# A change to a kernel

A Trainium2 kernel in raw Bass. Each change is traced through the code before it is run; then its result is given, and at the end why.

## The inputs

The reference program's inputs, by name, type and shape:

~~~text
L0_attn_x: float32 [2, 512, 256]
L0_attn_w_qkv: float32 [768, 256]
L0_attn_w_out: float32 [256, 256]
L0_ffn_Wg: float32 [16, 256]
L0_ffn_W1: float32 [16, 176, 256]
L0_ffn_W3: float32 [16, 176, 256]
L0_ffn_W2: float32 [16, 256, 176]
L0_ffn_Ws1: float32 [352, 256]
L0_ffn_Ws3: float32 [352, 256]
L0_ffn_Ws2: float32 [256, 352]
L0_c: float32 [2, 256]
L0_wmod: float32 [256, 1536]
L1_attn_Wq: float32 [256, 256]
L1_attn_bq: float32 [256]
L1_attn_Wk: float32 [16, 256]
L1_attn_bk: float32 [16]
L1_attn_Wv: float32 [16, 256]
L1_attn_bv: float32 [16]
L1_attn_Wo: float32 [256, 256]
L1_attn_bo: float32 [256]
L1_ffn_w12: float32 [8, 256, 256]
L1_ffn_w3: float32 [8, 256, 128]
L1_ffn_router_w: float32 [8, 256]
L1_ffn_expert_bias: float32 [8]
L1_ffn_sw1: float32 [1024, 256]
L1_ffn_sw2: float32 [1024, 256]
L1_ffn_sw3: float32 [256, 1024]
L1_c: float32 [2, 256]
L1_wmod: float32 [256, 1536]
~~~

## The kernel

This version passes the check below. Parts that the changes do not touch are left out, as marked.

~~~python
from contextlib import ExitStack
import numpy as np
import concourse.bass as bass
from concourse import mybir
F32 = mybir.dt.float32
F32R = mybir.dt.float32r
I32 = mybir.dt.int32
ACT = mybir.ActivationFunctionType
ALU = mybir.AluOpType
X = mybir.AxisListType.X
P = 128
B, S, D = 2, 512, 256
KC = D // P
NT = S // P
H, DH = 16, 16
UNITS = B * H
WIN = 64
KEYS0 = P + WIN
NEG = -2.0 ** 100
EPS = 1e-5
SCALE = DH ** -0.5
VW = 2 * DH
# ... lines 23 to 29 stand in the diff
SLOTS = 4
QUADS = UNITS // SLOTS
BQ = QUADS // B
WIDTH1 = [2 * P, 2 * P, 3 * P, 4 * P]
BANK1 = [(0, 0), (0, 2 * P), (1, 0), (2, 0)]
ORDER1 = [0, 1, 3, 2]
SPAN1 = sum((NT - kb) * P for kb in range(NT))
START1 = {kb: sum((NT - j) * P for j in ORDER1[:i]) for i, kb in enumerate(ORDER1)}
O_BANK = [6, 7]
SPAN0 = NT * KEYS0
# ... lines 40 to 53 left out
def build(nc, io, out):
    ctx = ExitStack()
    with ctx:
# ... lines 57 to 60 left out
        PS = ctx.enter_context(nc.psum_tensor("PS", [P, 8, 512], F32))
        q_scr = [nc.dram_tensor(f"q{l}_scr", [UNITS, ROWSM, S], F32, kind="Internal").ap() for l in range(2)]
        k0_scr = nc.dram_tensor("k0_scr", [UNITS, 2, DH, S], F32, kind="Internal").ap()
        k1_scr = nc.dram_tensor("k1_scr", [B, 2, DH, S], F32, kind="Internal").ap()
        x = sb("x", [P, B, NT, D])
        ident = sb("ident", [P, P])
        identR = sb("identR", [P, P], F32R)
        maskR = sb("maskR", [P, 5 * KEYS0 + 3 * P], F32R)
        mask0 = [maskR[:, 0:2 * KEYS0], maskR[:, KEYS0:3 * KEYS0]]
        mask0T = maskR[:, 3 * KEYS0:5 * KEYS0]
        mask1 = maskR[:, 5 * KEYS0:5 * KEYS0 + 2 * P]
# ... lines 72 to 119 left out
        nmx = sb("nmx", [P, UNITS * NT])
        mxT = [sb(f"mxT_{n}", [H * NT, B, P], F32R) for n in ("hi", "lo")]
# ... lines 122 to 163 left out
        modT_taken = sem("modT_taken")
# ... lines 165 to 175 left out
        qhi = sem("qhi")
        qlo = sem("qlo")
        v_taken = sem("v_taken")
        v1_taken = sem("v1_taken")
# ... lines 180 to 182 left out
        scr1_written = sem("scr1_written")
        k1_loaded = sem("k1_loaded")
# ... lines 185 to 196 left out
        at = []
        for l in range(2):
            at.append({n: sem(f"at{l}_{n}") for n in (
                "qk0", "qk1", "qk2", "qk3", "qm", "s", "mxd", "mt", "mhi", "mlo", "mw0", "mw1", "st", "p", "vs", "o", "oe",
                "rd", "on", "od", "oz", "oh", "ol")})
        ff = []
        for l in range(2):
            ff.append({n: sem(f"ff{l}_{n}") for n in (
                "w0", "w1", "hi_w", "split", "g", "u", "silu", "gu", "hid", "hi", "lo", "w2",
# ... lines 206 to 211 stand in the diff
        def store_maxima(eng, l, b):
            for part, done in ((0, "mhi"), (1, "mlo")):
                eng.wait_ge(at[l][done], b + 1)
                eng.dma_start(q_scr[l][b * H:(b + 1) * H, ROWS + part, :].rearrange("u (t q) -> u t q", q=P),
                              mxT[part][:, b, :].bitcast(F32)).then_inc(at[l][f"mw{b}"], 16)
        @block.sync
        def _(sp):
            def load(name, dst, src):
                sp.dma_start(dst, src).then_inc(loaded[name], 16)
            load("ct", ct[:, :, :, :], io["ct"])
            for b in range(B):
                load(f"x{b}", x[:, b, :, :], io["x"][b * S:(b + 1) * S, :].rearrange("(t p) d -> p t d", p=P))
            w0 = io["wmod0"].rearrange("(k p) n -> p k n", p=P)
            load("wmod0a", wmod[0][:, :, 0:2 * D], w0[:, :, 0:2 * D])
            load("ident", ident[:, :], io["ident"])
# ... lines 227 to 241 left out
            for n, (name, w) in enumerate((("wout0", OC), ("wq1", KC), ("wout1", OC))):
                if n:
                    sp.wait_ge(split, n)
                else:
                    sp.wait_ge(wqkv_ready, 1)
                load(name, w_flat[:, 0:w, :], io[name].rearrange("k p n -> p k n"))
            for b in range(B):
                for i, m in enumerate(ORDER0[b]):
                    u = b * H + 8 * (m % 2)
                    for part, done in ((0, qhi), (1, qlo)):
                        sp.wait_ge(done, 4 * b + i + 1)
                        src = qkR[part][:, m, :].bitcast(F32)
                        if m >= 2:
                            sp.dma_start(k0_scr[u:u + 8, part, :, :], src).then_inc(scr0_written[m], 16)
                        else:
                            for row in (2 * part, 2 * part + 1):
                                sp.dma_start(q_scr[0][u:u + 8, row * DH:(row + 1) * DH, :], src)\
                                    .then_inc(scr0_written[m], 16)
            def load_keys_major(l, u):
                s = u % SLOTS
                if u >= SLOTS:
                    sp.wait_ge(at[l]["st"], u - 3)
                sp.dma_start(qk[s][0:ROWSM, 0:S].bitcast(F32), q_scr[l][u, :, :]).then_inc(at[l][f"qk{s}"], 16)
                if l == 0:
                    rows = k0_scr[u, :, :, :].rearrange("r d t -> (r d) t")
                    for half in range(2):
                        sp.dma_start(qk[s][half * ROWS // 2:(half + 1) * ROWS // 2, S + WIN:].bitcast(F32), rows)\
                            .then_inc(at[l][f"qk{s}"], 16)
            def load_attention(l):
                for b in range(B):
                    sp.wait_ge(at[l][f"mw{b}"], 16 * 2)
                    for u in range(b * H, (b + 1) * H):
                        load_keys_major(l, u)
            store_maxima(sp, 0, 0)
            sp.wait_ge(consts, CONSTS)
            for m in range(4):
                sp.wait_ge(scr0_written[m], 16 * (4, 2)[m // 2] * B)
            load_attention(0)
            def load_ffn(l, p, s, i):
                if not (isinstance(p, int) and p == 0):
                    sp.wait_ge(ff[l]["split"], 2 * p + s - 1)
                sp.dma_start(fw[s][:, :], io[f"ffn{l}"][bass.ds(i, 1), :, :].rearrange("a p n -> (a p) n"))\
                    .then_inc(ff[l][f"w{s}"], 16)
            def load_ffn_all(l):
                for s in range(2):
                    load_ffn(l, 0, s, s)
                with sp.Fori(1, TILES[l] // 2) as p:
# ... lines 289 to 293 left out
            for b in range(B):
                for part, done in ((0, qhi), (1, qlo)):
                    sp.wait_ge(done, 4 * B + 3 * b + 3)
                    for c in range(KC):
                        u = b * H + 8 * c
                        for row in (2 * part, 2 * part + 1):
# ... lines 300 to 307 stand in the diff
            store_maxima(sp, 1, 0)
            sp.wait_ge(at[0]["st"], UNITS)
            load_attention(1)
            load_ffn_all(1)
            for b in range(B):
                for i in range(2):
                    sp.wait_ge(x_new, 2 * B * 3 + 2 * b + i + 1)
                    rows = slice(b * S + i * S // 2, b * S + (i + 1) * S // 2)
                    sp.dma_start(out[rows, :].rearrange("(t p) d -> p t d", p=P), x[:, b, 2 * i:2 * i + 2, :])\
                        .then_inc(out_written, 16)
            sp.wait_ge(out_written, 16 * 2 * B)
        @block.gpsimd
        def _(pool):
# ... lines 321 to 328 left out
            pool.wait_ge(loaded["ident"], 16)
            nc.gpsimd.tensor_copy(identR[:, :], ident[:, :]).then_inc(consts, 1)
            pool.wait_ge(loaded["mask"], 16)
            for to, (start, end) in ((0, (0, 2)), (2, (1, 3)), (4, (2, 5))):
                nc.gpsimd.tensor_copy(maskR[:, to * KEYS0:(to + end - start) * KEYS0],
                                      mask_raw[:, start * KEYS0:end * KEYS0]).then_inc(consts, 1)
# ... lines 335 to 339 left out
            for i, rows in enumerate([k1[ROWS:ROWSM, :, :]] + [t[ROWS:ROWSM, S + WIN:] for t in qk]):
# ... lines 341 to 343 left out
            for name, pair, raw in (("wout0", wout[0], w_flat[:, 0:OC, :]), ("wq1", wq1, w_flat[:, 0:KC, :]),
# ... lines 345 to 347 left out
                nc.gpsimd.tensor_tensor(pair[1][:, :, :], raw, pair[0][:, :, :].bitcast(F32), ALU.subtract)\
                    .then_inc(split, 1)
            def ge(s, value):
                if not (isinstance(value, int) and value <= 0):
                    pool.wait_ge(s, value)
            def take_values(g):
                if g >= 2:
                    pool.wait_ge(at[0]["o"], g - 1)
                for s in range(SLOTS):
                    nc.gpsimd.tensor_tensor(Vs[SLOTS * (g % 2) + s][:, :, 0:DH], V[:, :, SLOTS * g + s, :],
                                            zeroR[:, 0:NT * DH].bitcast(F32).rearrange("p (t d) -> p t d", d=DH), ALU.add)\
                        .then_inc(at[0]["vs"], 1)
            def out_low(l, g):
                pool.wait_ge(at[l]["oh"], g + 1)
                b, c = g // BQ, g % BQ
                nc.gpsimd.tensor_tensor(oT[b][1][:, c, :], oN, oT[b][0][:, c, :].bitcast(F32), ALU.subtract)\
                    .then_inc(at[l]["ol"], 1)
# ... lines 365 to 400 left out
        def _(pe):
            def ge(s, value):
                if not (isinstance(value, int) and value <= 0):
                    pe.wait_ge(s, value)
# ... lines 405 to 412 left out
            def shifts(l, j, bank):
                col = (0, 1, 3, 4)[j // 2] * D + (j % 2) * P
# ... lines 415 to 434 left out
            def gates(l):
                pe.wait_ge(scb_done, l + 1)
                if l == 0:
                    pe.wait_ge(loaded["wmod0b"], 16)
                    pe.wait_ge(v_taken, 2 * B)
                for g in range(2):
                    for b in range(B):
                        col = (2, 5)[g] * D
                        for k in range(KC):
                            ins = nc.tensor.matmul(PS[:, GATE_BANK[l] + g, b * D:(b + 1) * D],
                                                   scb[:, k * B + b, :],
                                                   wmod[l][:, k, col:col + D], start=k == 0, stop=k == KC - 1)
                ins.then_inc(mod_ps, 1)
            def norm_transposes(n):
                for b in range(B):
                    pe.wait_ge(xn_ready[b], n + 1)
                    if n == 0:
                        pe.wait_ge(loaded["ident"], 16)
                    if n == 2 and b == 0:
                        pe.wait_ge(gate_taken, 4)
                    if b == 1 and n < 3:
                        pe.wait_ge((modT_taken, modT_taken, shifts1_taken)[n], (1, 2, 1)[n])
# ... lines 457 to 463 left out
            def project0(b, m):
# ... lines 465 to 471 left out
                bank = BANK0[b][m]
                if m < 4:
                    product(PS[:, bank, :], lambda a, c: wqkv[a][:, c, m * P:(m + 1) * P],
                            lambda a, c: hR[a][:, c, b, :], KC).then_inc(proj, 1)
                    return
                for j in range(2):
                    t = 2 * (m - 4) + j
                    ins = product(PS[:, bank, j * D:(j + 1) * D], lambda a, c: hR[a][:, c, b, t * P:(t + 1) * P],
# ... lines 480 to 482 left out
            def project1(b, m):
# ... lines 484 to 491 left out
                bank = BANKS1[b][m]
                if m < 2:
                    ins = product(PS[:, bank, :], lambda a, c: wq1[a][:, c, m * P:(m + 1) * P],
                                  lambda a, c: hR[a][:, c, b, :], KC)
                elif m == 2:
                    for c in range(KC):
                        ins = nc.tensor.matmul(PS[:, bank, :], wkv1[:, c, 0:P], hF[:, c, b, :],
                                               start=c == 0, stop=c == KC - 1)
                else:
                    for t in range(NT):
                        for c in range(KC):
                            ins = nc.tensor.matmul(PS[:, bank, t * DH:(t + 1) * DH], hF[:, c, b, t * P:(t + 1) * P],
                                                   wkv1[:, c, P:], start=c == 0, stop=c == KC - 1)
                ins.then_inc(proj, 1)
# ... lines 506 to 518 stand in the diff
                                               k[:, t * P - before:(t + 1) * P], start=False, stop=True,
                                               skip_group_check=True)
# ... lines 521 to 530 stand in the diff
                    ins = nc.tensor.matmul(PS[:, bank, col + qt * P:col + WIDTH1[qt]], identR[:, :],
                                           mask1[:, 0:diagonal], start=False, stop=True, skip_group_check=True)
                    if qt:
                        ins.then_inc(a["s"], 1)
# ... lines 535 to 543 stand in the diff
                if l == 0:
# ... lines 545 to 575 stand in the diff
                                               qk[s][:, kb * P:kb * P + KEYS0], start=False, stop=True,
                                               skip_group_check=True)
                    ins.then_inc(a["st"], 1)
# ... lines 579 to 585 stand in the diff
                                           skip_group_check=True)
                ins.then_inc(a["st"], 1)
            def values(l, g):
                a = at[l]
                if g >= 2:
                    pe.wait_ge(a["oe"], g - 1)
                if l == 0:
                    pe.wait_ge(a["vs"], SLOTS * (g + 1))
                pe.wait_ge(a["p"], SLOTS * (g + 1))
                for kb in range(NT):
                    for s in range(SLOTS):
                        slot = SLOTS * (g % 2) + s
                        if l == 0:
                            col, n = kb * KEYS0, min(KEYS0, S - kb * P)
                            v = Vs[slot][:, kb, :]
                        else:
                            col, n = START1[kb], S - kb * P
                            v = V1[:, kb, g // BQ, :]
                        ins = nc.tensor.matmul(PS[s * VW:(s + 1) * VW, O_BANK[g % 2], kb * P:kb * P + n], v,
                                               probs[l][slot][:, col:col + n],
                                               start=kb == 0, stop=kb == NT - 1, skip_group_check=True,
                                               tile_position=(0, s * VW))
                ins.then_inc(a["o"], 1)
            def project_out(l, b, chunks, first, tiles=range(NT)):
                for t in tiles:
                    dst = PS[:, Y_BANK[b] + t // 2, (t % 2) * D:(t % 2 + 1) * D]
                    for c in chunks:
                        for i, (a, w) in enumerate(PASSES):
                            start = first and c == chunks[0] and i == 0
                            ins = nc.tensor.matmul(dst, oT[b][a][:, c, t * P:(t + 1) * P], wout[l][w][:, c, :],
                                                   start=start, stop=c == OC - 1 and i == len(PASSES) - 1,
                                                   skip_group_check=not first)
# ... lines 618 to 639 stand in the diff
                project_out(l, 0, range(OC), True, (0,))
            def next0(*ms):
                return [lambda m=m: project0(1, m) for m in ms]
            for m in range(6):
# ... lines 644 to 646 left out
            def out_projection(l):
                zero(*range(Y_BANK[1], Y_BANK[1] + 2))
                project_out(l, 0, range(OC), True, range(1, NT))
                pe.wait_ge(at[l]["ol"], QUADS - 1)
                project_out(l, 1, range(OC - 1), False)
                pe.wait_ge(at[l]["ol"], QUADS)
# ... lines 653 to 664 left out
            def combine_rows(l):
                pe.wait_ge(cp_ready, l + 1)
                for b in range(B):
                    for t in range(NT):
                        ins = nc.tensor.transpose(PS[0:SELK, 6 + b, t * P:(t + 1) * P], cparts[:, b, t, :], ident[:, :])
# ... lines 670 to 678 left out
            def zero(*banks):
                for bank in banks:
                    nc.tensor.matmul(PS[:, bank, :], zeroR[:, :], maskR[:, 0:S], start=True, stop=True)
            def ffn(l):
# ... lines 683 to 739 left out
                with pe.Fori(2, TILES[l] // 2) as p:
# ... lines 741 to 754 left out
            ffn(0)
            shifts1()
            gates(1)
            norm_transposes(2)
# ... lines 759 to 765 stand in the diff
            zero(0, 1, 2, 3)
            logits(1)
            ffn(1)
        @block.scalar
        def _(act):
            def ge(s, value):
                if not (isinstance(value, int) and value <= 0):
                    act.wait_ge(s, value)
            act.wait_ge(loaded["ct"], 16)
            nc.scalar.activation(sc[:, :, :, :], ct[:, :, :, :], ACT.Silu).then_inc(sc_done, 1)
            def gates(l):
                act.wait_ge(mod_ps, (3, 5)[l])
                bank = GATE_BANK[l]
                for g in range(2):
                    nc.scalar.activation(gate[:, l, g, :, :].rearrange("p b d -> p (b d)"), PS[:, bank + g, :],
                                         ACT.Copy, scale=2.0).then_inc(gate_taken, 1)
            def norm(n):
# ... lines 783 to 788 left out
                for b in range(B):
                    if b:
                        act.wait_ge(xt_ready, 2 * n + 2)
                        act.wait_ge(modT_taken, (1, 2, 4, 4)[n])
# ... lines 793 to 796 left out
                    for c in range(KC):
                        act.wait_ge(h_ready[b], 2 * n + c + 1)
                        nc.scalar.activation(hR[0][:, c, b, :], hF[:, c, b, :], ACT.Copy).then_inc(hi_ready, 1)
            act.wait_ge(loaded["wqkv"], 16)
            nc.scalar.activation(wqkv[0][:, :, :], w_raw[:, :, :], ACT.Copy).then_inc(wqkv_high, 1)
            norm(0)
            def mask_q(l, b, g, s):
                a = at[l]
                u = 4 * g + s
                ge(a["s"], (2, 3)[l] * (u - 3))
                head = g - BQ * b
                nc.scalar.activation(qm[s][:, :], qkR[0][:, bass.ds(head // 2, 1), :].rearrange("p m t -> p (m t)").bitcast(F32),
                                     ACT.Copy, scale=headmask[:, bass.ds(4 * head + s, 1)]).then_inc(a["qm"], 1)
            def mask_first(l, b):
                act.wait_ge(qhi, (0, 4 * B)[l] + (4, 3)[l] * b + 2)
# ... lines 812 to 825 stand in the diff
                for i in range(2):
                    act.wait_ge(proj, 6 * b + 4 + i + 1)
                    for j in range(2):
                        ins = nc.scalar.activation(
                            V[:, 2 * i + j, b * H:(b + 1) * H, 0:DH],
                            PS[:, 4 + 2 * b + i, j * D:(j + 1) * D].rearrange("p (h d) -> p h d", d=DH), ACT.Copy)
                    ins.then_inc(v_taken, 1)
            for m in range(4):
                act.wait_ge(proj, m + 1)
                nc.scalar.activation(qkR[0][:, m, :], PS[:, m, :], ACT.Copy, scale=SCALE if m < 2 else 1.0).then_inc(qhi, 1)
            mask_first(0, 0)
            take_v(0)
            for m in range(4):
# ... lines 839 to 845 stand in the diff
                    act.wait_ge(scr0_written[m], 16 * (4, 2)[m // 2])
                    act.wait_ge(q0F_ready, m + 1)
                    nc.scalar.activation(qkR[0][:, m, :], q0F[:, m, :], ACT.Copy).then_inc(qhi, 1)
            q0_high(ORDER0[1][:2])
            mask_first(0, 1)
# ... lines 851 to 879 stand in the diff
                    act.wait_ge(cT_ps, 2 * l + b + 1)
                    nc.scalar.activation(cT[:, b, :], PS[0:SELK, 6 + b, :], ACT.Copy).then_inc(cT_ready, 1)
            def take_table(l):
                for i in range(HALVES[l] * B):
                    act.wait_ge(cB_ps, l * HALVES[0] * B + i + 1)
                    nc.scalar.activation(cB[i % B][i // B], PS[:, 6 + i % B, :], ACT.Copy).then_inc(cB_ready, 1)
            def weights_high(l, p, s):
                f = ff[l]
                i = 2 * p + s
                ge(f[f"w{s}"], 16 * (p + 1))
                if isinstance(i, int) and i < 2:
                    if l:
                        act.wait_ge(ff[0]["w2"], 2 * TILES[0])
                else:
                    ge(f["w2"], 2 * (i - 1))
                nc.scalar.activation(fwR[s][0], fw[s][:, :], ACT.Copy).then_inc(f["hi_w"], 1)
            def ffn(l):
                f = ff[l]
                def silu(u, b):
                    ge(f["g"], u + 1)
                    nc.scalar.activation(gact[b], PS[:, 4, :], ACT.Silu).then_inc(f["silu"], 1)
                def high(u, b):
                    ge(f["w2"], u - 1)
                    nc.scalar.activation(hidR[b][0], hid[b], ACT.Copy).then_inc(f["hi"], 1)
                def early_unit(u, b):
                    ge(f["early_hid"], u - 1)
                    silu(u, b)
                    ge(f["early_hid"], u + 1)
                    high(u, b)
                def unit(u, b, routed):
                    if isinstance(u, int) and u < EU + B:
                        ge(f["early_hid"], u - 1)
                    else:
                        ge(f["gu"], u - 1 - EU)
                    silu(u, b)
                    if routed:
                        ge(f["hid"], u + 1 - 2 * SHT[l])
                    else:
                        ge(f["gu"], u + 1 - EU)
                    high(u, b)
                def pair(p, one, following, kind=None, beside=(None, None)):
                    for s in range(2):
                        for b in range(B):
# ... lines 923 to 927 left out
                            if s == 0 and beside[b]:
                                beside[b](l)
# ... lines 930 to 933 left out
                pair(1, unit, True, beside=(take_rows, take_table))
                for start, end in SPANS[l]:
                    with act.Fori(start, end - (end == pairs)) as p:
# ... lines 937 to 945 left out
            nc.scalar.activation(ez[:, :, :], lg[:, :, :], ACT.Exp).then_inc(ez_ready, 1)
            ffn(0)
            act.wait_ge(mod_ps, 4)
            nc.scalar.activation(modT[:, 1, :, :].rearrange("p j b -> p (j b)"), PS[:, 7, 8 * B:2 * 8 * B], ACT.Copy)\
                .then_inc(shifts1_taken, 1)
            gates(1)
# ... lines 952 to 954 left out
            nc.scalar.activation(bqs[:, :], bq[:, :], ACT.Copy, scale=SCALE).then_inc(act_order, 1)
            act.wait_ge(act_order, 1)
            def take_q1(b, m):
                act.wait_ge(proj, 6 * B + 4 * b + m + 1)
                bank = ((0, 1, 2), (7, 6, 7))[b][m]
                bias, scale = (bqs[:, m:m + 1], SCALE) if m < KC else (bk[:, :], 1.0)
                nc.scalar.activation(qF[:, m, :], PS[:, bank, :], ACT.Identity, bias=bias, scale=scale).then_inc(qF_ready, 1)
            def q1_high(b, m):
                act.wait_ge(qF_ready, 3 * b + m + 1)
                nc.scalar.activation(qkR[0][:, m, :], qF[:, m, :], ACT.Copy).then_inc(qhi, 1)
            for m in range(3):
                take_q1(0, m)
                q1_high(0, m)
            mask_first(1, 0)
# ... lines 969 to 983 stand in the diff
            norm(3)
            act.wait_ge(lg_ps, 2)
            nc.scalar.activation(ez[:, :, 0:EXPERTS[1]],
# ... lines 987 to 990 left out
        def _(dve):
# ... lines 992 to 996 left out
            def ge(s, value):
                if not (isinstance(value, int) and value <= 0):
                    dve.wait_ge(s, value)
            tt, ts, stt = nc.vector.tensor_tensor, nc.vector.tensor_scalar, nc.vector.scalar_tensor_tensor
# ... lines 1001 to 1014 left out
            def norm(n):
# ... lines 1016 to 1021 left out
                for _ in range(3):
                    then(tt(w, r, r, ALU.mult))
# ... lines 1024 to 1029 left out
                if n == 0:
                    dve.wait_ge(wqkv_high, 1)
                    tt(wqkv[1][:, :, :], w_raw[:, :, :], wqkv[0][:, :, :].bitcast(F32), ALU.subtract).then_inc(wqkv_ready, 1)
# ... lines 1033 to 1039 left out
                for b in range(B):
                    for c in range(KC):
                        dve.wait_ge(hi_ready, 2 * (2 * n + b) + c + 1)
                        tt(hR[1][:, c, b, :], hF[:, c, b, :], hR[0][:, c, b, :].bitcast(F32), ALU.subtract)\
                            .then_inc(hl_ready, 1)
            flatT = modT[:, :, :, :].rearrange("p l j b -> p (l j b)")
            def first_modulation():
# ... lines 1047 to 1049 left out
                ts(scales, scales, 1.0, None, ALU.add).then_inc(modT_taken, 1)
                dve.wait_ge(modT_taken, 1)
            def modulation_rest0():
# ... lines 1053 to 1055 left out
                ts(scales, scales, 1.0, None, ALU.add).then_inc(modT_taken, 1)
                dve.wait_ge(modT_taken, 2)
            def modulation1():
                dve.wait_ge(shifts1_taken, 1)
                for j in (2, 6):
                    scales = modT[:, 1, j:j + 2, :]
                    ts(scales, scales, 1.0, None, ALU.add).then_inc(modT_taken, 1)
                dve.wait_ge(modT_taken, 4)
            def gate_steps(l):
                g = gate[:, l, :, :, :].rearrange("p g b d -> p (g b d)")
                dve.wait_ge(gate_taken, 2 * (l + 1))
                then(ts(gsign, g, 0.0, 0.5, ALU.is_ge, ALU.subtract))
                then(stt(g, g, -1.0, g, ALU.mult, ALU.max))
                then(stt(g, g, 0.5, gsign, ALU.max, ALU.mult))
            for b in range(B):
                dve.wait_ge(loaded[f"x{b}"], 16)
                statistics(b, range(NT))(b + 1)
            norm(0)
# ... lines 1074 to 1080 stand in the diff
                        nc.vector.tensor_reduce(nmx[:, bass.ds(NT * u + 2 * i, 2)],
                                                PS[:, 2 * h + i, 0:2 * KEYS0].rearrange("p (t k) -> p t k", k=KEYS0),
                                                X, ALU.max, negate=True).then_inc(a["mxd"], 1)
                    return
                for bank, qt, k, w in ((0, 0, 2, 2 * P), (1, 2, 1, 3 * P), (2, 3, 1, 4 * P)):
                    ge(a["s"], 3 * u + bank + 1)
                    nc.vector.tensor_reduce(nmx[:, bass.ds(NT * u + qt, k)],
                                            PS[:, 3 * h + bank, 0:k * w].rearrange("p (t k) -> p t k", k=w),
                                            X, ALU.max, negate=True).then_inc(a["mxd"], 1)
# ... lines 1090 to 1096 stand in the diff
                blocks = oF.rearrange("p (j c) -> p j c", c=VW)
                dve.wait_ge(a["o"], g + 1)
                nc.vector.transpose(oF, PS[:, O_BANK[g % 2], :]).then_inc(a["oe"], 1)
                dve.wait_ge(a["oe"], g + 1)
                nc.vector.reciprocal(rden[:, :], blocks[:, :, DH]).then_inc(a["rd"], 1)
                dve.wait_ge(a["rd"], g + 1)
                tt(blocks[:, :, 0:DH], blocks[:, :, 0:DH], rden[:, :].unsqueeze(2).to_broadcast([P, NT * VW // 8, DH]),
                   ALU.mult).then_inc(a["on"], 1)
                dve.wait_ge(a["on"], g + 1)
                ge(a["ol"], g)
                nc.vector.transpose(oN, oF).then_inc(a["od"], 1)
                dve.wait_ge(a["od"], g + 1)
                if l:
                    nc.vector.memset(oN[:, 0:1], 0.0).then_inc(a["oz"], 1)
                    dve.wait_ge(a["oz"], g + 1)
                nc.vector.tensor_copy(oT[g // BQ][0][:, g % BQ, :], oN).then_inc(a["oh"], 1)
# ... lines 1113 to 1139 stand in the diff
            def gated(l, which, banks, done, count):
                n = 2 * l + which
                aggregate = None
                for k in range(2 * B):
# ... lines 1144 to 1147 left out
                    tt(tmp, y, gate[:, l, which, b, :].unsqueeze(1).to_broadcast([P, 2, D]), ALU.mult).then_inc(y_gated, 1)
# ... lines 1149 to 1151 left out
                    tt(x[:, b, 2 * i:2 * i + 2, :], x[:, b, 2 * i:2 * i + 2, :], tmp, ALU.add).then_inc(x_new, 1)
# ... lines 1153 to 1157 left out
            def add_output_bias():
                dve.wait_ge(loaded["bo"], 16)
                gated_bias = ytmp[:, 0:B, :]
                then(tt(gated_bias, gate[:, 1, 0, :, :], bo[:, :].unsqueeze(1).to_broadcast([P, B, D]), ALU.mult))
                for b in range(B):
                    ins = tt(x[:, b, :, :], x[:, b, :, :], gated_bias[:, b, :].unsqueeze(1).to_broadcast([P, NT, D]), ALU.add)
# ... lines 1164 to 1166 left out
            def early_product(l, u):
                f = ff[l]
                ge(f["early_lo"], u - 1)
                dve.wait_ge(f["silu"], u + 1)
                dve.wait_ge(f["u"], u + 1)
                tt(hid[u % 2], gact[u % 2], PS[:, 5, :], ALU.mult).then_inc(f["early_hid"], 1)
            def ranks(values, k, m, tril, beside=lambda i: None):
                A, Bv = cmpA[:, :, 0:m, 0:m], cmpB[:, :, 0:m, 0:m]
                shape = [P, B * NT, m, m]
                own = values.unsqueeze(3).to_broadcast(shape)
                other = values.unsqueeze(2).to_broadcast(shape)
                tt(A, other, own, ALU.is_gt)
                beside(0)
                then(tt(Bv, other, own, ALU.is_equal))
# ... lines 1181 to 1187 left out
            def combine_parts(c, E):
# ... lines 1189 to 1192 left out
                tt(rows[:, :, 16:16 + E], c, hi, ALU.subtract).then_inc(cp_ready, 1)
            def router0():
# ... lines 1195 to 1199 left out
                tt(lg[:, :, :], raw, r4[0][:, :].unsqueeze(2).to_broadcast([P, T, E]), ALU.subtract).then_inc(z_ready, 1)
# ... lines 1201 to 1232 left out
            def ffn(l):
                f = ff[l]
                def unit(u, b, half):
# ... lines 1236 to 1239 left out
                    tt(hid[b] if half is None else gu[b], gact[b], PS[:, 5, :], ALU.mult).then_inc(f["gu"], 1)
                    if half is not None:
                        ge(f["gu"], u + 1 - EU)
                        tt(hid[b], gu[b], cB[b][half], ALU.mult).then_inc(f["hid"], 1)
                    ge(f["hi"], u + 1)
                    tt(hidR[b][1], hid[b], hidR[b][0].bitcast(F32), ALU.subtract).then_inc(f["lo"], 1)
                def pair(p, kind):
                    for s in range(2):
                        half = (s + SHT[l]) % HALVES[l] if routed(l, kind, s) else None
                        for b in range(B):
                            if half is not None and isinstance(p, int) and b == 0:
# ... lines 1251 to 1254 left out
                for start, end in SPANS[l]:
                    with dve.Fori(start, end) as p:
# ... lines 1257 to 1271 left out
            def q1_low(b):
                for m in range(3):
                    dve.wait_ge(qhi, 4 * B + 3 * b + m + 1)
                    tt(qkR[1][:, m, :], qF[:, m, :], qkR[0][:, m, :].bitcast(F32), ALU.subtract).then_inc(qlo, 1)
            def take_v1(b):
                dve.wait_ge(proj, 6 * B + 4 * b + 4)
                tt(V1[:, :, b, 0:DH], PS[:, (3, 6)[b], 0:NT * DH].rearrange("p (t d) -> p t d", d=DH),
                   bv[:, :].unsqueeze(1).to_broadcast([P, NT, DH]), ALU.add).then_inc(v1_taken, 1)
            q1_low(0)
# ... lines 1281 to 1292 stand in the diff
            norm(3)
            router1()
            ffn(1)
def shape_tables():
    q = np.arange(P)[:, None]
    c = np.arange(KEYS0)[None, :]
    band = (c >= q) & (c <= q + WIN)
    later = np.where(band, 0.0, NEG)
    first = np.where(band & (c >= WIN), 0.0, NEG)
    causal = np.where(np.arange(P)[None, :] < q, 0.0, NEG)
    bandT = np.where((c >= q) & (c <= q + WIN), 0.0, NEG)
    mask = np.concatenate([first, later, bandT, causal, np.full((P, P), NEG), causal.T], 1).astype(np.float32)
    headmask = (q // DH == np.arange(H)[None, :] % (P // DH)).astype(np.float32)
# ... lines 1306 to 1309 left out
    return {"ident": np.eye(P, dtype=np.float32), "mask": mask, "tri": np.ascontiguousarray(tri),
# ... lines 1311 to 1313 left out
def by_output_rows(w):
    w = np.pad(w.T.reshape(H, DH, D), ((0, 0), (0, VW - DH), (0, 0)))
# ... lines 1316 to 1324 left out
def kernel(**inputs):
# ... lines 1326 to 1329 left out
    arrays = {
        "x": i["L0_attn_x"].reshape(B * S, D),
# ... lines 1332 to 1354 left out
~~~

## The check

Each version is built for the chip and then run in the instruction-level simulator with its race detector on. The run must end, and the outputs must be finite and agree with the reference within bounds. A version can fail by a data race, a semaphore race, a deadlock, NaN or inf, wrong values, a read of memory that it has not written, or a refusal by the build. The simulator fills memory that was never written with NaN and refuses most reads of bytes that still belong to an earlier tile.

## Change 1, to the kernel above

~~~diff
--- before.py
+++ after.py
@@ -23,7 +23,8 @@
 OC = H * VW // P
 ROWS = 4 * DH
 ROWSM = ROWS + 2
-MAX_BANK = [4, 6]
+MAX_AT = [[(4, 0), (0, 0)], [(6, 0), (5, 2 * P)]]
+LEAD = 8
 Y_BANK = [0, 2]
 LOGIT_BANK = 5
 GATE_BANK = [6, 5]
@@ -206,6 +207,10 @@
                 "early_hid", "early_lo")})
         ORDER0 = ((0, 1, 2, 3), (0, 2, 1, 3))
         SPANS = [[(2, TILES[0] // 2)], [(2, SHT[1] // 2), (SHT[1] // 2, TILES[1] // 2)]]
+        def key_bank(l, u):
+            if l == 0:
+                return 2 + 2 * (u % 2)
+            return 3 if u < LEAD else 3 * (u % 2)
         def routed(l, p, s):
             return 2 * p + s >= SHT[l]
         block = ctx.enter_context(nc.Block())
@@ -300,8 +305,7 @@
                             sp.dma_start(q_scr[1][u:u + 8, row * DH:(row + 1) * DH, :], qkR[part][:, c, :].bitcast(F32))\
                                 .then_inc(scr1_written, 16)
                     sp.dma_start(k1_scr[b, part, :, :], qkR[part][0:DH, 2, :].bitcast(F32)).then_inc(scr1_written, 16)
-            sp.wait_ge(scr1_written, 16 * 10 * B)
-            for b in range(B):
+                sp.wait_ge(scr1_written, 16 * 10 * (b + 1))
                 for r in range(2):
                     sp.dma_start(k1[32 * r:32 * r + 32, b, :].bitcast(F32),
                                  k1_scr[b, :, :, :].rearrange("l r t -> (l r) t")).then_inc(k1_loaded, 16)
@@ -506,13 +510,14 @@
             def scores(l, g, s, b):
                 a = at[l]
                 u = 4 * g + s
+                alone = isinstance(u, int) and u >= H + LEAD
                 ge(a["qm"], u + 1)
                 if l == 0:
                     k = qkR[0][:, bass.ds(2 + (g - BQ * b) // 2, 1), :].rearrange("p m t -> p (m t)")
                     for t in range(NT):
-                        bank, col = 2 * (s % 2) + t // 2, (t % 2) * KEYS0
+                        bank, col = (0 if alone else 2 * (s % 2)) + t // 2, (t % 2) * KEYS0
                         if t % 2 == 0:
-                            ge(a["mxd"], 2 * (u - 2) + t // 2 + 1)
+                            ge(a["mxd"], 2 * (u - 1 if alone else u - 2) + t // 2 + 1)
                             nc.tensor.matmul(PS[:, bank, 0:2 * KEYS0], identR[:, :], mask0[t // 2], start=True, stop=True)
                         before = WIN * (t > 0)
                         ins = nc.tensor.matmul(PS[:, bank, col + WIN - before:col + KEYS0], qm[s][:, t * P:(t + 1) * P],
@@ -521,10 +526,14 @@
                         if t % 2:
                             ins.then_inc(a["s"], 1)
                     return
-                ge(a["mxd"], 3 * (u - 1))
+                if not alone:
+                    ge(a["mxd"], 3 * (u - 1))
                 for qt in range(NT):
                     bank, col = BANK1[qt]
-                    bank += 3 * (s % 2)
+                    if alone:
+                        pe.wait_ge(a["mxd"], 3 * (u - 1) + bank + 1)
+                    else:
+                        bank += 3 * (s % 2)
                     diagonal = WIDTH1[qt] - qt * P
                     nc.tensor.matmul(PS[:, bank, col:col + WIDTH1[qt]], qm[s][:, qt * P:(qt + 1) * P],
                                      qkR[0][:, 2, 0:WIDTH1[qt]], start=True, stop=True)
@@ -535,9 +544,8 @@
             def max_rows(l, b):
                 a = at[l]
                 pe.wait_ge(a["mxd"], (2, 3)[l] * H * (b + 1))
-                if b:
-                    pe.wait_ge(a["mlo"], 1)
-                nc.tensor.transpose(PS[0:H * NT, MAX_BANK[l], 0:P], nmx[:, b * H * NT:(b + 1) * H * NT], ident[:, :])\
+                bank, col = MAX_AT[l][b]
+                nc.tensor.transpose(PS[0:H * NT, bank, col:col + P], nmx[:, b * H * NT:(b + 1) * H * NT], ident[:, :])\
                     .then_inc(a["mt"], 1)
             def maxima_pass(l, beside):
                 pe.wait_ge(consts, CONSTS)
@@ -545,31 +553,40 @@
                     pe.wait_ge(qlo, 4)
                 else:
                     pe.wait_ge(v1_taken, 1)
-                for b in range(B):
-                    pe.wait_ge(qhi, (4, 6)[b] if l == 0 else 4 * B + 3 * (b + 1))
+                pe.wait_ge(qhi, 4 if l == 0 else 4 * B + 3)
+                for s in range(SLOTS):
+                    scores(l, 0, s, 0)
+                    for work in beside[0][s]:
+                        work()
+                with pe.Fori(1, BQ) as g:
                     for s in range(SLOTS):
-                        scores(l, BQ * b, s, b)
-                        for work in beside[b][s]:
-                            work()
-                    if b:
-                        if l:
-                            pe.wait_ge(v1_taken, 2)
-                        max_rows(l, 0)
-                        if l == 0:
-                            pe.wait_ge(qhi, 4 * B)
-                    with pe.Fori(BQ * b + 1, BQ * (b + 1)) as g:
-                        for s in range(SLOTS):
-                            scores(l, g, s, b)
-                max_rows(l, 1)
+                        scores(l, g, s, 0)
+                pe.wait_ge(qhi, 6 if l == 0 else 4 * B + 6)
+                for s in range(SLOTS):
+                    scores(l, BQ, s, 1)
+                    for work in beside[1][s]:
+                        work()
+                if l:
+                    pe.wait_ge(v1_taken, 2)
+                max_rows(l, 0)
+                if l == 0:
+                    pe.wait_ge(qhi, 4 * B)
+                for u in range(H + SLOTS, H + LEAD):
+                    scores(l, u // SLOTS, u % SLOTS, 1)
             def keys_major(l, u):
                 a = at[l]
                 s, b = u % SLOTS, u // H
                 pe.wait_ge(a[f"qk{s}"], (48, 16)[l] * (u // SLOTS + 1))
+                first = key_bank(l, u)
                 if u >= 2:
-                    pe.wait_ge(a["p"], u - 1)
+                    pe.wait_ge(a["p"], u - 1 if first != key_bank(l, u - 1) else u)
+                if u == 0:
+                    pe.wait_ge(a["mxd"], (2, 3)[l] * (H + LEAD))
+                if l and u == LEAD:
+                    pe.wait_ge(a["mxd"], 3 * UNITS)
                 if l == 0:
                     for kb in range(NT):
-                        bank, col = 2 * (s % 2) + kb // 2, (kb % 2) * KEYS0
+                        bank, col = first + kb // 2, (kb % 2) * KEYS0
                         if kb % 2 == 0:
                             nc.tensor.matmul(PS[:, bank, 0:2 * KEYS0], identR[:, :], mask0T, start=True, stop=True)
                         ins = nc.tensor.matmul(PS[:, bank, col:col + KEYS0], qk[s][:, S + WIN + kb * P:S + WIN + (kb + 1) * P],
@@ -579,7 +596,7 @@
                     return
                 for kb in ORDER1:
                     n = (NT - kb) * P
-                    bank, col = 3 * (s % 2) + START1[kb] // S, START1[kb] % S
+                    bank, col = first + START1[kb] // S, START1[kb] % S
                     nc.tensor.matmul(PS[:, bank, col:col + n], k1[:, b, kb * P:(kb + 1) * P], qk[s][:, kb * P:S],
                                      start=True, stop=True)
                     ins = nc.tensor.matmul(PS[:, bank, col:col + P], identR[:, :], mask1T, start=False, stop=True,
@@ -618,22 +635,21 @@
                     if t % 2 and chunks[-1] == OC - 1:
                         ins.then_inc(y_ps, 1)
             def values_pass(l):
-                for s in range(2):
-                    keys_major(l, s)
                 if l == 0:
                     shifts_rest0()
                     gates(0)
-                pe.wait_ge(at[l]["mlo"], B)
-                if l == 0:
+                    pe.wait_ge(modT_taken, 2)
                     pe.wait_ge(gate_taken, 2)
-                for s in range(2, SLOTS):
-                    keys_major(l, s)
-                for g in range(1, QUADS):
-                    keys_major(l, SLOTS * g)
-                    keys_major(l, SLOTS * g + 1)
-                    values(l, g - 1)
-                    keys_major(l, SLOTS * g + 2)
-                    keys_major(l, SLOTS * g + 3)
+                for u in range(UNITS):
+                    if u < LEAD:
+                        scores(l, BQ + (LEAD + u) // SLOTS, u % SLOTS, 1)
+                    if l and u % H == 0:
+                        pe.wait_ge(k1_loaded, 16 * 2 * (u // H + 1))
+                    keys_major(l, u)
+                    if u == LEAD:
+                        max_rows(l, 1)
+                    if u >= SLOTS and u % SLOTS == 1:
+                        values(l, u // SLOTS - 1)
                 values(l, QUADS - 1)
                 pe.wait_ge(split, (1, 3)[l])
                 pe.wait_ge(at[l]["ol"], BQ)
@@ -759,7 +775,6 @@
             for m in range(4):
                 project1(0, m)
             maxima_pass(1, ([[lambda m=m: project1(1, m)] for m in range(4)], [[]] * SLOTS))
-            pe.wait_ge(k1_loaded, 16 * 2 * B)
             values_pass(1)
             out_projection(1)
             norm_transposes(3)
@@ -812,14 +827,18 @@
                 act.wait_ge(loaded["headmask"], 16)
                 for s in range(SLOTS):
                     mask_q(l, b, BQ * b, s)
-            def mask_rest(l, b):
-                with act.Fori(BQ * b + 1, BQ * (b + 1)) as g:
+            def mask_rest(l):
+                with act.Fori(1, BQ) as g:
                     for s in range(SLOTS):
-                        mask_q(l, b, g, s)
+                        mask_q(l, 0, g, s)
+            def mask_lead(l):
+                for u in range(H + SLOTS, H + LEAD + SLOTS):
+                    mask_q(l, 1, u // SLOTS, u % SLOTS)
             def max_high(l, b):
                 a = at[l]
                 act.wait_ge(a["mt"], b + 1)
-                nc.scalar.activation(mxT[0][:, b, :], PS[0:H * NT, MAX_BANK[l], 0:P], ACT.Copy).then_inc(a["mhi"], 1)
+                bank, col = MAX_AT[l][b]
+                nc.scalar.activation(mxT[0][:, b, :], PS[0:H * NT, bank, col:col + P], ACT.Copy).then_inc(a["mhi"], 1)
                 if b:
                     store_maxima(act, l, b)
             def take_v(b):
@@ -839,7 +858,7 @@
                 act.wait_ge(proj, 6 + m + 1)
                 nc.scalar.activation(q0F[:, m, :], PS[:, (5, 6, 7, 5)[m], :], ACT.Copy, scale=SCALE if m < 2 else 1.0)\
                     .then_inc(q0F_ready, 1)
-            mask_rest(0, 0)
+            mask_rest(0)
             act.wait_ge(at[0]["s"], 2 * H)
             def q0_high(ms):
                 for m in ms:
@@ -851,29 +870,32 @@
             q0_high(ORDER0[1][2:])
             take_v(1)
             max_high(0, 0)
-            mask_rest(0, 1)
-            max_high(0, 1)
+            mask_lead(0)
             def exponentials(l, u):
                 a = at[l]
-                g, h, slot = u // SLOTS, u % 2, u % (2 * SLOTS)
+                g, slot, first = u // SLOTS, u % (2 * SLOTS), key_bank(l, u)
                 if g >= 2 and u % SLOTS == 0:
                     act.wait_ge(a["o"], g - 1)
                 act.wait_ge(a["st"], u + 1)
                 if l == 0:
                     nc.scalar.activation(
                         probs[l][slot][:, 0:SPAN0].rearrange("p (a k) -> p a k", k=2 * KEYS0),
-                        PS[:, 2 * h:2 * h + 2, 0:2 * KEYS0], ACT.Exp)\
+                        PS[:, first:first + 2, 0:2 * KEYS0], ACT.Exp)\
                         .then_inc(a["p"], 1)
                     return
-                flat = PS[:, 3 * h:3 * h + 3, :].rearrange("p a q -> p (a q)")
+                flat = PS[:, first:first + 3, :].rearrange("p a q -> p (a q)")
                 nc.scalar.activation(probs[l][slot][:, 0:SPAN1], flat[:, 0:SPAN1], ACT.Exp).then_inc(a["p"], 1)
             def attention(l):
                 if l == 0:
+                    gates(0)
                     act.wait_ge(split, 3)
+                act.wait_ge(qlo, (4 * B, 4 * B + 3 * B)[l])
                 for u in range(UNITS):
                     exponentials(l, u)
-                    if l == 0 and u == 1:
-                        gates(0)
+                    if u < SLOTS:
+                        mask_q(l, 1, BQ + BQ - 1, u)
+                    if u == LEAD:
+                        max_high(l, 1)
             attention(0)
             def take_rows(l):
                 for b in range(B):
@@ -969,15 +991,14 @@
             act.wait_ge(qlo, 4 * B + 3)
             for m in range(3):
                 take_q1(1, m)
-            mask_rest(1, 0)
+            mask_rest(1)
             act.wait_ge(scr1_written, 16 * 10)
             act.wait_ge(at[1]["s"], 3 * H)
             for m in range(3):
                 q1_high(1, m)
             mask_first(1, 1)
             max_high(1, 0)
-            mask_rest(1, 1)
-            max_high(1, 1)
+            mask_lead(1)
             attention(1)
             for i in range(2):
                 weights_high(1, 0, i)
@@ -1074,7 +1095,7 @@
             def maxima(l, g, s):
                 a = at[l]
                 u = 4 * g + s
-                h = s % 2
+                h = 0 if isinstance(u, int) and u >= H + LEAD else s % 2
                 if l == 0:
                     for i in range(2):
                         ge(a["s"], 2 * u + i + 1)
@@ -1090,7 +1111,8 @@
             def max_low(l, b):
                 a = at[l]
                 dve.wait_ge(a["mhi"], b + 1)
-                tt(mxT[1][:, b, :], PS[0:H * NT, MAX_BANK[l], 0:P], mxT[0][:, b, :].bitcast(F32), ALU.subtract)\
+                bank, col = MAX_AT[l][b]
+                tt(mxT[1][:, b, :], PS[0:H * NT, bank, col:col + P], mxT[0][:, b, :].bitcast(F32), ALU.subtract)\
                     .then_inc(a["mlo"], 1)
             def outputs(l, g):
                 a = at[l]
@@ -1113,27 +1135,35 @@
             def maxima_first(l, b):
                 for s in range(SLOTS):
                     maxima(l, BQ * b, s)
-            def maxima_rest(l, b):
-                with dve.Fori(BQ * b + 1, BQ * (b + 1)) as g:
+            def maxima_rest(l):
+                with dve.Fori(1, BQ) as g:
                     for s in range(SLOTS):
                         maxima(l, g, s)
+            def maxima_lead(l):
+                for u in range(H + SLOTS, H + LEAD):
+                    maxima(l, u // SLOTS, u % SLOTS)
             def outputs_pass(l):
-                for g in range(QUADS):
-                    outputs(l, g)
+                for u in range(UNITS):
+                    if u < LEAD:
+                        maxima(l, BQ + (LEAD + u) // SLOTS, u % SLOTS)
+                    if u == LEAD:
+                        max_low(l, 1)
+                    if u >= SLOTS and u % SLOTS == 1:
+                        outputs(l, u // SLOTS - 1)
+                outputs(l, QUADS - 1)
             for m in range(4):
                 dve.wait_ge(qhi, m + 1)
                 stt(qkR[1][:, m, :], PS[:, m, :], SCALE if m < 2 else 1.0, qkR[0][:, m, :].bitcast(F32),
                     ALU.mult, ALU.subtract).then_inc(qlo, 1)
             maxima_first(0, 0)
-            maxima_rest(0, 0)
+            maxima_rest(0)
             for i, m in enumerate(ORDER0[1]):
                 dve.wait_ge(qhi, 4 + i + 1)
                 tt(qkR[1][:, m, :], q0F[:, m, :], qkR[0][:, m, :].bitcast(F32), ALU.subtract).then_inc(qlo, 1)
             maxima_first(0, 1)
             spread_silu(0)
             max_low(0, 0)
-            maxima_rest(0, 1)
-            max_low(0, 1)
+            maxima_lead(0)
             modulation_rest0()
             gate_steps(0)
             outputs_pass(0)
@@ -1281,12 +1311,11 @@
             take_v1(0)
             maxima_first(1, 0)
             take_v1(1)
-            maxima_rest(1, 0)
+            maxima_rest(1)
             q1_low(1)
             maxima_first(1, 1)
             max_low(1, 0)
-            maxima_rest(1, 1)
-            max_low(1, 1)
+            maxima_lead(1)
             add_output_bias()
             outputs_pass(1)
             add_attention(1)
~~~

### Trace

1. Hunks in order.
 - `MAX_AT` replaces `MAX_BANK`: layer 0 uses bank 4, then bank 0; layer 1 uses bank 6, then bank 5 at column 256. `LEAD = 8`.
 - `key_bank`: layer 0 gives banks 2-3 or 4-5; layer 1 gives banks 3-5 for u<8, then 0-2 or 3-5.
 - SP: the `scr1_written` wait and the k1 loads move inside the b loop.
 - `scores`: units 24..31 are "alone", on banks 0-1 (layer 0) or 0-2 (layer 1), with new `mxd` waits.
 - `max_rows` loses its `mlo` wait.
 - `maxima_pass` stops at unit 23.
 - `keys_major`: new banks, and new `p` and `mxd` waits.
 - `values_pass`: interleaves scores 24..31, keys, `max_rows(l, 1)` and values; it waits on `k1_loaded` per b and drops `mlo`. The later full `k1_loaded` wait is removed.
 - ACT: `mask_lead` covers units 20..27, `attention` masks 28..31, and `max_high(l, 1)` follows exp 8. `gates(0)` moves up.
 - DVE: `h = 0` for alone units; `maxima_lead` covers 20..23; `outputs_pass` does 24..31, `max_low` and outputs.

2. Constants: UNITS=32, H=16, SLOTS=4, QUADS=8, BQ=4, H+LEAD=24. In `values_pass`, `BQ + (LEAD + u) // SLOTS` is 6 for u=0..3 and 7 for u=4..7, so the units are 24..31. Masks number 4 + 12 + 4 + 8 + 4 = 32, and maxima 4 + 12 + 4 + 4 + 8 = 32. Nothing is skipped.

3. Can the interleaving deadlock in layer 0?
 - Mask 27 waits s≥48, met by unit 23. Score 23 starts on mxd≥43, met by DVE's `maxima_lead`.
 - Score 24 needs qm≥25 (in `mask_lead`) and mxd≥47. Keys 0 needs mxd≥48. DVE supplies both.
 - Exp 0 needs st≥1; mask 28 then needs s≥50, which is unit 24. Score 28 at u=4 needs qm≥29, after exp 0.
 - At u=5 DVE does maxima 29, then `outputs(0)`, which needs o≥1. PE does score 29, keys 5, `values(0)` with p≥4. Score 30 then needs mxd≥59, and maxima 29 precedes the output.
 - At u=8 PE issues keys 8, then the transpose on mxd≥64. ACT does exp 8 (o≥1 comes from `values(0)`), then `max_high` on mt≥2. DVE's `max_low` comes before `outputs(1)`, so `store_maxima` gets mlo≥2. No cycle appears.
 - `load_attention` needs mw1 only from unit 16 on.

4. Does `shifts_rest0()` lose a guard by moving ahead of keys 0? Its body is left out, so its bank is not visible. Formerly the qk0 wait led back through mw0 and mhi to ACT work after `take_v(1)`. Now score 20 needs `ge(a["qm"], u + 1)` = 21, and that increment is in `mask_lead(0)`, after `take_v(1)` and `max_high(0, 0)` on ACT's FIFO. The banks 6-7 reads are therefore still ordered first. `modT_taken` 2 and `gate_taken` 2 guard the results.

5. Layer 0 banks. Alone scores use 0-1 and keys use 2-5.
 - Keys 0 writes 2-3 after mxd≥48, so unit 23 has been read.
 - Keys 1 writes 4-5, where the first maxima sat in bank 4. Its qk1 load follows `sp.wait_ge(at[l]["mw0"], 32)`, which follows mhi and mlo, so both readers are done.
 - `max_rows(0, 1)` writes bank 0 after mxd≥64. The output projection reaches bank 0 after ol≥4, which follows `max_low` in DVE order. Layer 0 closes.

6. Layer 1 k1 loads. For each b, SP issues two DMAs `.then_inc(k1_loaded, 16)`, 64 in all. Formerly one wait, `pe.wait_ge(k1_loaded, 16 * 2 * B)`, took the full count. Now at u=0 PE does `pe.wait_ge(k1_loaded, 16 * 2 * (u // H + 1))`, which is 32.
 Can increments of b=1 meet that 32? The b=1 loads need `qlo` 4B+6 and `scr1_written` 320. Those come from `q1_high(1, m)`, `q1_low(1)` and SP's own stores, all finished without PE passing the wait at u=0. Indeed score 16 waits qhi≥4B+6, so that work is under way well before `values_pass(1)`.
 SP has no wait on `k1_loaded` itself between the batches: `scr1_written` counts stores, and k1_loaded is waited on only by PE. Not settled here is whether all four loads can be in flight together, so that the count of 32 could mix portions of all four.
 The Trainium skill's DMA page warns of exactly this: two DMAs in flight sharing one semaphore let a wait pass before the earlier one has landed; it asks for one semaphore per in-flight slot, and says completion is not FIFO per issuing engine. The other partial waits are different: `act.wait_ge(scr1_written, 16 * 10)` precedes `q1_high(1, m)`, so b=1's stores cannot yet exist. For k1_loaded no wait of SP on the semaphore itself stands between the batches. This may be a wait that different increments can meet.

7. `sp.wait_ge(scr1_written, 16 * 10 * (b + 1))` itself: b=0 has 8 q stores and 2 k1 stores, 160. The b=1 stores are issued after that wait, so it closes.

8. Layer 1 bank 5. Keys cover 1280 columns: starts are kb0 0, kb1 512, kb3 896, kb2 1024. With first=3, kb2 fills bank 5 columns 0..255, and exp reads `flat[:, 0:SPAN1]`, which includes them.
 - Keys 0 waits mxd≥72 and keys 8 waits mxd≥96, so the handover of score banks is sound. Keys 7 waits p≥7.
 - Keys 8 is on banks 0-2 and waits p≥`u - 1` = 7, so exp 7 may still read banks 3-5. Straight after it, `max_rows(1, 1)` writes bank 5 column 256, having waited only for mxd≥96. Nothing orders exp 7 before it.
 - Keys 9 waits p≥8, then writes bank 5 columns 0..255, while `max_high` and `max_low` may be reading columns 256..383. The `mlo` wait is gone, and qk1's unit 9 load waits only st≥6.
 The PSUM page says collisions are by bank × quadrant, not by address, so disjoint columns do not help. This is a second fault, a bank conflict.

9. Remaining places. Bank 6 for layer 1's first maxima: v1_taken≥2 precedes `max_rows`, and `values(1, 0)` follows qk loads that follow mw0. Aliasing of probs with qkR or qm cannot be seen, since the allocations are left out. Operands keep their engines, and no GpSimd instruction gains a PSUM operand.

10. Weighing: two suspect places stand, both in layer 1. The k1_loaded wait of 32 at u=0 comes first, before any key matmul. The bank 5 conflict comes at u=8 and u=9. The first failure is expected to be a semaphore race on `k1_loaded`, with the bank conflict as the alternative report.

Verdict before the run: it fails with a semaphore race (chance of passing: 9 in 100).

### Result

The version failed with a data race.

~~~text
PsumBankConflict: PSUM bank conflict (core 0): PE WRITE(PS) and the earlier Activation READ(PS) both use PSUM bank 3, partitions 0-31, and nothing orders them: the earlier instruction is Activation instruction #300 and engine PE is only synchronized with Activation instructions through #297.
Prior Instruction I-4036 : ACT Activation wait:S[at1_st]>=1 out=[dt.float32@pr0_set:[[1280, 128], [1, 1280]]] in=[dt.float32@PS_set+1536:[[4096, 128], [1, 1280]], 0, 1, 0] func=ActivationFunctionType.Exp  update:S[at1_p]++1
Current Instruction I-2382 :  PE Matmult wait:S[at1_qk1]>=16 out=[dt.float32@PS_set+1536:[[4096, 128], [1, 512]]] in=[dt.float32r@qk_slot1_set:[[1088, 128], [1, 512]], dt.float32r@k1_set:[[1024, 128], [1, 128]]] start_tensor_calc=True stop_tensor_calc=True tile_size=(128, 128) tile_position=(0, 0) 
~~~

## Trying a fix

The Activation instruction is layer 1's exponential of unit 0: it waits `at1_st` >= 1 and reads 1280 columns from offset 1536, bank 3. The PE matmul waits `at1_qk1` >= 16 and writes 512 columns there: unit 1, kb 0. `key_bank` gives 3 for both units, yet `keys_major` waits on `p` only under `if u >= 2`, which suited alternating banks. PE is ordered only through Activation #297, not #300. Unit 1 must wait for `p` >= 1. Dropping the threshold and using `ge` supplies it; unit 0 and layer 0's unit 1 still skip. Bank 5 has the same slip in step 8: the transpose needs exp 7, and keys 9 needs `mlo` = 2. For step 6's `k1_loaded`, the patch also makes SP wait for b=0's completions before b=1's loads.

~~~diff
--- before.py
+++ after.py
@@ -307,4 +307,6 @@
                     sp.dma_start(k1_scr[b, part, :, :], qkR[part][0:DH, 2, :].bitcast(F32)).then_inc(scr1_written, 16)
                 sp.wait_ge(scr1_written, 16 * 10 * (b + 1))
+                if b:
+                    sp.wait_ge(k1_loaded, 16 * 2 * b)
                 for r in range(2):
                     sp.dma_start(k1[32 * r:32 * r + 32, b, :].bitcast(F32),
@@ -579,6 +581,5 @@
                 pe.wait_ge(a[f"qk{s}"], (48, 16)[l] * (u // SLOTS + 1))
                 first = key_bank(l, u)
-                if u >= 2:
-                    pe.wait_ge(a["p"], u - 1 if first != key_bank(l, u - 1) else u)
+                ge(a["p"], u - 1 if first != key_bank(l, u - 1) else u)
                 if u == 0:
                     pe.wait_ge(a["mxd"], (2, 3)[l] * (H + LEAD))
@@ -646,6 +647,10 @@
                     if l and u % H == 0:
                         pe.wait_ge(k1_loaded, 16 * 2 * (u // H + 1))
+                    if l and u == LEAD + 1:
+                        pe.wait_ge(at[l]["mlo"], B)
                     keys_major(l, u)
                     if u == LEAD:
+                        if l:
+                            pe.wait_ge(at[l]["p"], LEAD)
                         max_rows(l, 1)
                     if u >= SLOTS and u % SLOTS == 1:
~~~

Keys 1 now follows exp 0, the transpose follows exp 7, and keys 9 follows both readers of the maxima. The b=1 key loads start only after `k1_loaded` reaches 32. No cycle appears: exp 0 needs only keys 0, exp 8 needs `values(1, 0)` from u=5, and `max_low` precedes `outputs(1, 1)`. The main remaining risk is aliasing among left-out allocations, or a layer 1 ordering not reached before this report. Chance of passing: 82 in 100.

The patched version passed the check.

The run confirms that the patched version orders exp 0 before keys 1; it was not run on a chip. The patch cures the fault. The waits around the bank 5 transpose and on `k1_loaded` were not tested alone, so the run does not prove them. Given up: keys 9 overlapping the maxima's readers. The second maxima could instead use bank 7, with `mlo` awaited before `values(1, 1)` (not run).

## Why change 1 failed

The deciding rule is from the Trainium skill's PSUM page: two engines must not touch one bank and quadrant unordered. In the earlier kernel `3 * (s % 2)` gave neighbouring units different banks, so the second unit's keys needed no wait. The scores that PE now runs in between do not need the exponential either. By that page a chip is harmed too (not run): `PSUM_COLLISION` and wrong reads, besides scores overwritten before use.

The trace in hindsight. Step 8 went wrong by omission. It checked "Keys 0 waits mxd≥72", "Keys 8" and "Keys 7 waits p≥7", but never u=1. Step 5 did keys 1 only for layer 0, where the banks differ.

Step 8's own conflict is sound by the code: nothing orders exp 7 against the bank 5 transpose, or keys 9 against that transpose's readers. No run reported it, since the first one stopped earlier; the patched version closes it with waits on `p` and `mlo`.

Step 10 therefore left out the keys 1 place, and it ranked step 6's `k1_loaded` first. PE meets that wait at u=0, before the reported matmul, yet no report came, so it was not this check's first failure. In the failing version SP has no wait on `k1_loaded` itself, but its wait for `scr1_written` 320 covers b=1's `k1_scr` stores, which follow b=0's loads on the same queue and the same engines, so those loads have landed before b=1's loads start. In the patched version SP also waits on `k1_loaded`; in both, the later increments are ordered after those that PE's wait counts.

To carry over. When a change makes consecutive units reuse the same PSUM banks where they used to alternate, run the first reuse (here u=1) through every `if` guard around the writer's wait for the reader, separately for each layer.
